# A change to a kernel

A Trainium2 kernel in Tile. Each change is traced through the code before it is run; then its result is given, and at the end why.

## The inputs

From the reference program:

~~~python
kernel_name = 'mk_sandwich_d2_jaxref_r8_be8f3e'
~~~

The reference program's inputs, by name, type and shape:

~~~text
L0_attn_x: float32 [4, 1024, 128]
L0_attn_Wqkv: float32 [384, 128]
L0_attn_Wout: float32 [128, 128]
L0_ffn_w_ln1: float32 [128]
L0_ffn_Wq: float32 [128, 1024]
L0_ffn_Wkva: float32 [128, 48]
L0_ffn_Wkvb: float32 [16, 512]
L0_ffn_Wo: float32 [1024, 128]
L0_ffn_w_ln2: float32 [128]
L0_ffn_Wgate: float32 [128, 8]
L0_ffn_expert_bias: float32 [8]
L0_ffn_Wg: float32 [8, 128, 64]
L0_ffn_Wu: float32 [8, 128, 64]
L0_ffn_Wd: float32 [8, 64, 128]
L0_ffn_sWg: float32 [1, 128, 64]
L0_ffn_sWu: float32 [1, 128, 64]
L0_ffn_sWd: float32 [1, 64, 128]
L1_attn_w_qkv: float32 [128, 384]
L1_ffn_U1: float32 [128, 32]
L1_ffn_V1: float32 [32, 512]
L1_ffn_b1: float32 [512]
L1_ffn_U2: float32 [512, 32]
L1_ffn_V2: float32 [32, 128]
L1_ffn_b2: float32 [128]
~~~

## The kernel

This version passes the check below.

~~~python
import math
from collections import deque
from contextlib import ExitStack
import concourse.bass as bass
import concourse.tile as tile
from concourse import mybir
from concourse._compat import with_exitstack
from concourse.masks import make_identity
F32 = mybir.dt.float32
AF = mybir.ActivationFunctionType
ALU = mybir.AluOpType
AX = mybir.AxisListType
PSUM = bass.MemoryType.PSUM
P = 128
B, T, D = 4, 1024, 128
NT = T // P
H = 16
NG = 4
DK = 8
EPS = 1e-5
E, I = 8, 64
R = 16
NEG = -1e30
LEAST = -3e38
LIGHT, SPARE, RING = range(3)
class Task:
    def __init__(self, gen, pieces=0):
        self.gen = gen
        self.left = pieces
        self.done = False
        self.kind = None
        self.ready = 0
    def look(self, step=0):
        if self.kind is None and not self.done:
            self.piece(step)
        return self.kind
    def piece(self, step=0):
        before, said = self.kind, next(self.gen, None)
        if before is not None:
            self.left = max(0, self.left - 1)
        if said is None:
            self.done = True
            return
        self.kind, wait = said if isinstance(said, tuple) else (said, 1 if before else 0)
        self.ready = step + wait
    def finish(self):
        while not self.done:
            self.piece()
def free_size(x):
    n = 1
    for d in x.shape[1:]:
        n *= d
    return n
class Metered:
    def __init__(self, engine, name, owed):
        self.engine, self.name, self.owed = engine, name, owed
    def __getattr__(self, op):
        call = getattr(self.engine, op)
        if not callable(call):
            return call
        def counted(*args, **kw):
            if self.name == "PE":
                moving = args[1] if op == "transpose" else kw["rhs"]
                weights = args[1] if op == "transpose" else kw["lhsT"]
                rows, cols = (-(-n // 32) / 4 for n in (weights.shape[0], free_size(weights)))
                n = 128 if op == "transpose" else 2 * free_size(moving)
                self.owed["PE"] += 0.833 * n * rows * cols
            elif self.name in self.owed:
                n = max(free_size(x) for x in (*args, *kw.values()) if hasattr(x, "shape"))
                self.owed[self.name] += 190 + n * (0.82 if self.name == "ACT" else 0.45 if op == "tensor_scalar" else 1.04)
            return call(*args, **kw)
        return counted
class MeteredCore:
    def __init__(self, nc):
        self.owed = {"PE": 0.0, "ACT": 0.0, "DVE": 0.0}
        self.tensor = Metered(nc.tensor, "PE", self.owed)
        self.scalar = Metered(nc.scalar, "ACT", self.owed)
        self.vector = Metered(nc.vector, "DVE", self.owed)
        self.gpsimd, self.sync = nc.gpsimd, nc.sync
    def pass_step(self):
        gone, self.owed["PE"] = self.owed["PE"], 0.0
        for e in ("ACT", "DVE"):
            self.owed[e] = min(max(0.0, self.owed[e] - gone - 400), 3000.0)
    def behind(self):
        return max(self.owed["ACT"], self.owed["DVE"]) - self.owed["PE"]
@with_exitstack
def sandwich(ctx: ExitStack, tc: tile.TileContext, a: dict, out: bass.AP):
    nc = MeteredCore(tc.nc)
    ET = mybir.EngineType
    ctx.enter_context(tc.manual_schedule(engines={ET.PE, ET.Activation, ET.DVE, ET.Pool, ET.SP}))
    const = ctx.enter_context(tc.tile_pool(name="const", bufs=1))
    pool1 = ctx.enter_context(tc.tile_pool(name="pool1", bufs=1))
    pool2 = ctx.enter_context(tc.tile_pool(name="pool2", bufs=2))
    pool3 = ctx.enter_context(tc.tile_pool(name="pool3", bufs=3))
    pool4 = ctx.enter_context(tc.tile_pool(name="pool4", bufs=4))
    pool6 = ctx.enter_context(tc.tile_pool(name="pool6", bufs=6))
    ps_s = ctx.enter_context(tc.tile_pool(name="ps_s", bufs=3, space=PSUM))
    ps_av = ctx.enter_context(tc.tile_pool(name="ps_av", bufs=1, space=PSUM))
    ps_m = ctx.enter_context(tc.tile_pool(name="ps_m", bufs=1, space=PSUM))
    def ctile(shape, name):
        return const.tile(shape, F32, tag=name, name=name)
    def load(shape, src, name):
        t = ctile(shape, name)
        nc.sync.dma_start(out=t, in_=src)
        return t
    def mtile(name):
        return ps_m.tile([P, 512], F32, tag="m", name=name)
    def rtile(name):
        return ps_s.tile([P, 2, 512], F32, tag="s", name=name)
    xs = []
    for b in range(B):
        xb = ctile([P, NT, D], f"x{b}")
        xs.append(xb)
        if b == 0:
            nc.sync.dma_start(out=xb, in_=a["L0_attn_x"][b].rearrange("(n p) d -> p n d", p=P))
    wqkv_n = pool2.tile([P, 4, D], F32, tag="ta", name="wqkv_n")
    nc.scalar.dma_start(out=wqkv_n[:, 0:3], in_=a["L0_attn_Wqkv"].rearrange("(s p) d -> p s d", p=P))
    nc.scalar.dma_start(out=wqkv_n[:, 3], in_=a["L0_attn_Wout"])
    for b in range(1, B):
        nc.sync.dma_start(out=xs[b], in_=a["L0_attn_x"][b].rearrange("(n p) d -> p n d", p=P))
    col = lambda v: v.rearrange("(p o) -> p o", o=1)
    stage = pool1.tile([P, 5 * 512], F32, tag="h", name="stage")
    wq = stage[:, 0 : H * 64]
    wkvb = stage[0:R, 1024 : 1024 + H * 32]
    wo_n = stage[:, 1536:2048].rearrange("p (g e) -> p g e", g=NG)
    w3_n = stage[:, 2048 : 2048 + 3 * D]
    nc.sync.dma_start(out=wq, in_=a["L0_ffn_Wq"])
    nc.sync.dma_start(out=wkvb, in_=a["L0_ffn_Wkvb"])
    wo_v = a["L0_ffn_Wo"].rearrange("(g j r) e -> j r g e", g=NG, j=4)
    for j in range(4):
        nc.sync.dma_start(out=wo_n[32 * j : 32 * j + 32], in_=wo_v[j, 0:32])
    nc.sync.dma_start(out=w3_n, in_=a["L1_attn_w_qkv"])
    wkva = load([P, 48], a["L0_ffn_Wkva"], "wkva")
    wln1 = load([P, 1], col(a["L0_ffn_w_ln1"]), "wln1")
    wln2 = load([P, 1], col(a["L0_ffn_w_ln2"]), "wln2")
    cos, sin = ctile([P, T], "cos"), ctile([P, T], "sin")
    for j in range(4):
        nc.sync.dma_start(out=cos[32 * j : 32 * j + 32], in_=a["rope_cos"][32:64])
        nc.sync.dma_start(out=sin[32 * j : 32 * j + 32], in_=a["rope_sin"][32:64])
    wgate = load([P, E], a["L0_ffn_Wgate"], "wgate")
    ebias = load([P, E], a["L0_ffn_expert_bias"].partition_broadcast(P), "ebias")
    wg = load([P, E, I], a["L0_ffn_Wg"].rearrange("e c i -> c e i"), "wg")
    wu = load([P, E, I], a["L0_ffn_Wu"].rearrange("e c i -> c e i"), "wu")
    wd = load([P, E // 2, D], a["L0_ffn_Wd"].rearrange("(q w) i c -> (w i) q c", w=2), "wd")
    swg = load([P, I], a["L0_ffn_sWg"][0], "swg")
    swu = load([P, I], a["L0_ffn_sWu"][0], "swu")
    swd = ctile([2 * I, D], "swd")
    for k in range(2):
        nc.sync.dma_start(out=swd[I * k : I * k + I], in_=a["L0_ffn_sWd"][0])
    u1, v1 = ctile([P, 2, 32], "u1"), ctile([64, 512], "v1")
    for k in range(2):
        nc.sync.dma_start(out=u1[:, k], in_=a["L1_ffn_U1"])
        nc.sync.dma_start(out=v1[32 * k : 32 * k + 32], in_=a["L1_ffn_V1"])
    b1 = load([P, 4], a["L1_ffn_b1"].rearrange("(f p) -> p f", p=P), "b1")
    u2 = load([P, 4, 32], a["L1_ffn_U2"].rearrange("(f p) r -> p f r", p=P), "u2")
    v2 = ctile([P, D], "v2")
    for k in range(4):
        nc.sync.dma_start(out=v2[32 * k : 32 * k + 32], in_=a["L1_ffn_V2"])
    b2 = load([P, D], a["L1_ffn_b2"].partition_broadcast(P), "b2")
    ident = ctile([P, P], "ident")
    make_identity(tc.nc, ident)
    one_rows = ctile([P, 4], "one_rows")
    nc.gpsimd.memset(one_rows, 0.0)
    nc.gpsimd.affine_select(
        out=one_rows, in_=one_rows, compare_op=ALU.not_equal, fill=1.0, base=-DK, pattern=[[-32, 4]],
        channel_multiplier=1,
    )
    one_row = ctile([P, 1], "one_row")
    nc.vector.tensor_reduce(one_row, one_rows, AX.X, ALU.add)
    minus_half = ctile([P, NT], "minus_half")
    nc.gpsimd.memset(minus_half, -0.5)
    no_max = ctile([4, P], "no_max")
    nc.gpsimd.memset(no_max, 0.0)
    w1 = ctile([P, 4, D], "w1")
    psw = mtile("psw")
    for s in range(4):
        nc.tensor.transpose(psw[:, s * P : (s + 1) * P], wqkv_n[:, s, :], ident)
    nc.scalar.copy(w1.rearrange("p s e -> p (s e)"), psw)
    cmask = ctile([P, P], "cmask")
    one_row2 = ctile([P, 1], "one_row2")
    tri = ctile([P, E, E], "tri")
    e_sel = ctile([32 + E, E, I], "e_sel")
    w2l = ctile([P, H, R], "w2l")
    w2r = ctile([P, H, 32], "w2r")
    w2o = ctile([P, 2, D], "w2o")
    wkl = ctile([P, 2, 64], "wkl")
    wkr = ctile([P, 2, 32], "wkr")
    w3 = ctile([P, 3, D], "w3")
    swapped = ctile([P, T], "swapped")
    strips = [ctile([P, 2, T], f"strips{i}") for i in range(3)]
    def clear(t):
        nc.gpsimd.memset(t, 0.0)
        nc.gpsimd.tensor_tensor(t[:, 1], t[:, 1], one_row.to_broadcast([P, T]), ALU.add)
    clear(strips[0])
    vs = [ctile([P, NT, H * (DK + 1) + 32 - DK - 1], f"vals{i}") for i in range(2)]
    def by_head(v, t):
        return v[:, t, 0 : H * (DK + 1)].rearrange("p t (h d) -> p t h d", h=H)
    def ones_behind(v):
        nc.gpsimd.memset(v, 0.0)
        for t in range(2):
            nc.gpsimd.memset(by_head(v, slice(4 * t, 4 * t + 4))[:, :, :, DK : DK + 1], 1.0)
    def prepare_weights():
        yield LIGHT
        nc.gpsimd.memset(cmask, 0.0)
        nc.gpsimd.affine_select(
            out=cmask, in_=cmask, compare_op=ALU.is_ge, fill=NEG, base=0, pattern=[[-1, P]], channel_multiplier=1
        )
        nc.gpsimd.memset(one_row2, 0.0)
        for j in range(2):
            nc.gpsimd.affine_select(
                out=one_row2, in_=one_row2, compare_op=ALU.not_equal, fill=1.0, base=-64 * j - R, pattern=[[0, 1]],
                channel_multiplier=1,
            )
        nc.gpsimd.memset(tri, 1.0)
        nc.gpsimd.affine_select(
            out=tri, in_=tri, compare_op=ALU.is_gt, fill=0.0, base=0, pattern=[[1, E], [-1, E]], channel_multiplier=0
        )
        nc.gpsimd.memset(e_sel, 0.0)
        for k in range(2):
            nc.gpsimd.affine_select(
                out=e_sel, in_=e_sel, compare_op=ALU.not_equal, fill=1.0, base=-32 * k, pattern=[[-1, E], [0, I]],
                channel_multiplier=1,
            )
        yield SPARE
        wq_h = wq.rearrange("p (h r) -> p h r", h=H)
        blocks = pool1.tile([P, NG, 4, R], F32, tag="attT", name="blocks")
        nc.gpsimd.memset(blocks, 0.0)
        psw = mtile("psw")
        for g in range(NG):
            nc.tensor.transpose(psw[:, R * g : R * g + R], wkvb[:, P * g : P * g + P], ident[0:R, 0:R])
        for j in range(4):
            rows = slice(32 * j, 32 * j + 32)
            nc.vector.tensor_copy(blocks[rows, :, j, :], psw[rows, 0 : NG * R].rearrange("p (g c) -> p g c", g=NG))
        yield SPARE
        wqn_T = pool1.tile([P, NG, P], F32, tag="y1", name="wqn_T")
        wqn = pool2.tile([P, NG, P], F32, tag="ta", name="wqn")
        for g in range(NG):
            nc.gpsimd.tensor_copy(wqn[:, g].rearrange("p (j r) -> p j r", j=4), wq_h[:, 4 * g : 4 * g + 4, 0:32])
        psw = mtile("psw")
        for g in range(NG):
            nc.tensor.transpose(psw[:, g * P : (g + 1) * P], wqn[:, g], ident)
        nc.vector.tensor_copy(wqn_T.rearrange("p g x -> p (g x)"), psw)
        yield SPARE
        nc.gpsimd.tensor_copy(w2r, wq_h[:, :, 32:64])
        psw = mtile("psw")
        for g in range(NG):
            nc.tensor.matmul(
                psw[:, 64 * g : 64 * g + 64], lhsT=wqn_T[:, g, :], rhs=blocks[:, g].rearrange("p j c -> p (j c)"),
                start=True, stop=True,
            )
        nc.vector.tensor_copy(w2l.rearrange("p h c -> p (h c)"), psw[:, 0 : H * R])
        yield SPARE
        psw = mtile("psw")
        for g in range(NG):
            nc.tensor.matmul(
                psw[64 * (g % 2) : 64 * (g % 2) + 64, (g // 2) * P : (g // 2 + 1) * P],
                lhsT=blocks[:, g].rearrange("p j c -> p (j c)"), rhs=wo_n[:, g, :], start=True, stop=True,
            )
        nc.vector.tensor_copy(w2o.rearrange("p s e -> p (s e)"), psw[:, 0 : 2 * D])
        yield LIGHT
        nc.gpsimd.memset(wkl, 0.0)
        for j in range(2):
            nc.gpsimd.tensor_copy(wkl[:, j, 0:R], wkva[:, 0:R])
            nc.gpsimd.tensor_copy(wkr[:, j], wkva[:, 16:48])
        yield LIGHT
        nc.gpsimd.tensor_copy(w3.rearrange("p s e -> p (s e)"), w3_n)
        nc.vector.tensor_scalar(swd, swd, 0.5, None, ALU.mult)
        nc.vector.tensor_scalar(u2, u2, 0.5, None, ALU.mult)
    def stats(src, mv, ts=range(NT)):
        for i in ts:
            yield LIGHT, 0 if i > ts[0] else 1
            st = pool3.tile([P, 6], F32, tag="st", name="st")
            nc.vector.bn_stats(st, src[:, i, :])
            nc.vector.bn_aggr(mv[:, i, :], st)
    def new_stats():
        return pool4.tile([P, NT, 2], F32, tag="mv", name="mv")
    def inv_root(v, tag="rs", ts=range(NT)):
        rs = pool4.tile([P, NT], F32, tag=tag, name="rs")
        t = slice(ts[0], ts[-1] + 1)
        nc.vector.tensor_scalar(rs[:, t], v[:, t], EPS, None, ALU.add)
        nc.gpsimd.tensor_tensor(rs[:, t], rs[:, t], minus_half[:, t], ALU.pow)
        return rs
    def scaled(dst, src, rs, mean=None, on_act=True, ts=range(NT)):
        for i in ts:
            yield LIGHT, 0 if i > ts[0] else 2
            if i == ts[0] and mean is not None and on_act:
                nb = pool4.tile([P, NT], F32, tag="nb", name="nb")
                t = slice(ts[0], ts[-1] + 1)
                nc.vector.scalar_tensor_tensor(nb[:, t], mean[:, t], -1.0, rs[:, t], ALU.mult, ALU.mult)
            o, x, r = dst[:, i, :], src[:, i, :], rs[:, i : i + 1]
            if not on_act:
                nc.vector.tensor_scalar(o, x, mean[:, i : i + 1], r, ALU.subtract, ALU.mult)
            elif mean is None:
                nc.scalar.activation(o, x, AF.Copy, scale=r)
            else:
                nc.scalar.activation(o, x, AF.Identity, bias=nb[:, i : i + 1], scale=r)
    def normed(dst, src, on_act=True, ts=range(NT)):
        mv = new_stats()
        yield from stats(src, mv, ts)
        rs = inv_root(mv[:, :, 1], ts=ts)
        yield from scaled(dst, src, rs, mv[:, :, 0], on_act, ts)
    def add_normed(b, y, on_act=True, cs=range(2), tag="xm"):
        yield LIGHT
        t = pool1.tile([P, NT, D], F32, tag=tag, name="ynorm")
        yield from normed(t, y, on_act, range(4 * cs[0], 4 * cs[-1] + 4))
        for c in cs:
            yield LIGHT
            half = slice(4 * c, 4 * c + 4)
            nc.gpsimd.tensor_tensor(xs[b][:, half], xs[b][:, half], t[:, half], ALU.add)
    def transposed(dst, srcs, weight=None):
        ps = rtile("ps_t")
        for i, src in enumerate(srcs):
            nc.tensor.transpose(ps[:, i // 4, (i % 4) * P : (i % 4 + 1) * P], src, ident)
        flat = ps.rearrange("p c x -> p (c x)")[:, 0 : P * len(srcs)]
        if weight is None:
            nc.scalar.copy(dst, flat)
        else:
            nc.scalar.activation(dst, flat, AF.Copy, scale=weight)
    def tiles(t):
        return [t[:, i, :] for i in range(NT)]
    def new_xT(name, tag="xT"):
        return pool2.tile([P, T], F32, tag=tag, name=name)
    def normed_transposed(b, xT, tag, on_act=True):
        yield LIGHT
        xn = pool1.tile([P, NT, D], F32, tag=tag, name="xn")
        yield from normed(xn, xs[b], on_act)
        yield RING, 1
        transposed(xT, tiles(xn))
    def product(w, xT, name):
        ps = rtile(name)
        n = w.shape[1]
        for c in range(2):
            nc.tensor.matmul(ps[0:n, c, :], lhsT=w, rhs=xT[:, 512 * c : 512 * c + 512], start=True, stop=True)
        return ps[0:n].rearrange("p c x -> p (c x)")
    def project(packed, w, xT, copy):
        yield RING, 1
        t = pool2.tile([P, T], F32, tag=f"packed{len(packed)}", name="packed")
        packed.append(t)
        copy(t, product(w, xT, "ps_p"))
    def spread8(n, packed, g):
        t = strips[n % 3]
        for half, src in enumerate(packed):
            for j in range(4):
                nc.sync.dma_start(
                    out=t[32 * j : 32 * j + DK, half, :], in_=src[32 * g + DK * j : 32 * g + DK * j + DK, :]
                )
        return t
    def values8(v, xT, w, copy):
        yield RING
        ps = rtile("ps_v")
        for i in range(NT):
            nc.tensor.matmul(
                ps[:, i // 4, (i % 4) * P : (i % 4 + 1) * P], lhsT=xT[:, i * P : (i + 1) * P], rhs=w,
                start=True, stop=True,
            )
        copy(
            by_head(v, slice(0, NT))[:, :, :, 0:DK],
            ps.rearrange("p c (t h d) -> p (c t) h d", t=4, h=H),
        )
    def head8(v, kt, h):
        return v[:, kt, (DK + 1) * h : (DK + 1) * h + 32]
    def negated_rows(mx, h, places):
        yield LIGHT
        neg = pool2.tile([P, 4, 4], F32, tag="neg", name="neg")
        nc.vector.tensor_reduce(neg, mx.rearrange("p t a j c -> p t (a j) c"), AX.X, ALU.max, negate=True)
        yield SPARE, 1
        ps = mtile("ps_n")
        nc.tensor.transpose(ps[0:16, 0:P], neg.rearrange("p q j -> p (q j)"), ident)
        nT = pool2.tile([16, P], F32, tag="nT", name="nT")
        nc.scalar.copy(nT, ps[0:16, 0:P])
        for q in range(4):
            at, j = slice((4 * h + q) * P, (4 * h + q + 1) * P), 4 * q
            for rows in places:
                n = rows.shape[0]
                nc.sync.dma_start(out=rows[:, at], in_=nT[j : j + n, :])
                j += n
    def out_projection(attT, w, c, evacuate):
        ps = mtile("ps_o")
        n = w.shape[1]
        for i in range(4):
            tok = slice(i * P, (i + 1) * P)
            for g in range(n):
                nc.tensor.matmul(
                    ps[:, i * P : (i + 1) * P], lhsT=attT[:, g, tok], rhs=w[:, g, :], start=g == 0, stop=g == n - 1
                )
        evacuate(c, ps.rearrange("p (i e) -> p i e", i=4))
    def to_tokens(num, dst, width):
        ps = mtile("ps_a")
        for i in range(4):
            nc.tensor.transpose(ps[:, i * P : (i + 1) * P], num[:, i * P : (i + 1) * P], ident)
        ps4 = ps.rearrange("p (i j r) -> p i j r", i=4, j=4)
        rec = pool2.tile([P, 4, 4], F32, tag="rec3", name="rec3")
        nc.vector.reciprocal(rec, ps4[:, :, :, width])
        nc.vector.tensor_tensor(
            dst.rearrange("p i (j d) -> p i j d", j=4), ps4[:, :, :, 0:width],
            rec.unsqueeze(3).to_broadcast([P, 4, 4, width]), ALU.mult,
        )
    step_now = [0]
    def strips_free(n):
        return 24 * (n - 2)
    class First:
        width, has_max, scale, pieces = DK, False, float(1.0 / math.sqrt(DK)), (21, 21)
        def __init__(self, b):
            self.b = b
            self.att_free = False
        def take_in(self):
            self.xT = new_xT("xT1")
            self.unit = {}
            yield from normed_transposed(self.b, self.xT, "xn", on_act=False)
            self.packed = []
            for s in range(2):
                yield from project(self.packed, w1[:, s], self.xT, nc.vector.tensor_copy)
            self.v = vs[self.b % 2]
            if self.b < 2:
                ones_behind(self.v)
            yield from values8(self.v, self.xT, w1[:, 2], nc.vector.tensor_copy)
        def prepare(self, g, n):
            yield LIGHT
            if 0 < n < 3:
                clear(strips[n])
            assert step_now[0] >= strips_free(n)
            self.unit[g] = spread8(n, self.packed, g)
        def rows(self, g, pp, jj):
            t = self.unit[g]
            r = slice(32 * (2 * pp + jj), 32 * (2 * pp + jj) + 32)
            return t[r, 0], t[r, 1]
        def values(self, g, kt, j):
            return head8(self.v, kt, 4 * g + j)
        def clip(self, o):
            nc.vector.tensor_scalar(o, o, float(math.exp(10.0)), float(math.exp(-10.0)), ALU.min, ALU.max)
        def result(self, g, h):
            if g == 0 and h == 0:
                self.att = pool2.tile([P, NT, D], F32, tag="y", name="att1")
            return self.att[:, 4 * h : 4 * h + 4, 32 * g : 32 * g + 32]
        def tail(self):
            b = self.b
            yield RING
            attT = pool1.tile([P, T], F32, tag="attT", name="att1T")
            transposed(attT, tiles(self.att))
            self.att_free = True
            yield RING, 1
            y = pool1.tile([P, NT, D], F32, tag="y1", name="y1")
            ps = rtile("ps_o")
            for i in range(NT):
                nc.tensor.matmul(
                    ps[:, i // 4, (i % 4) * P : (i % 4 + 1) * P], lhsT=attT[:, i * P : (i + 1) * P], rhs=w1[:, 3],
                    start=True, stop=True,
                )
            nc.vector.tensor_copy(y.rearrange("p n e -> p (n e)"), ps.rearrange("p c x -> p (c x)"))
            yield from add_normed(b, y, on_act=False)
    def roped(dst, w, xT):
        n = w.shape[1]
        rb = pool1.tile([P, T], F32, tag="rb", name="rb")
        nc.scalar.copy(rb[0:n], product(w, xT, "pa"))
        for o in range(2):
            nc.sync.dma_start(out=swapped[o:n:2, :], in_=rb[1 - o : n : 2, :])
        nc.vector.tensor_tensor(dst[0:n], rb[0:n], cos[0:n], ALU.mult)
        for c in range(2):
            yield LIGHT, 2 * (1 - c)
            cols = slice(512 * c, 512 * c + 512)
            nc.gpsimd.tensor_tensor(swapped[0:n, cols], swapped[0:n, cols], sin[0:n, cols], ALU.mult)
            nc.gpsimd.tensor_tensor(dst[0:n, cols], dst[0:n, cols], swapped[0:n, cols], ALU.add)
    class Second:
        width, has_max, scale, pieces = R, True, 0.125, (21, 75)
        def __init__(self, b):
            self.b = b
        def take_in(self):
            b = self.b
            self.att_free = False
            self.unit = {}
            yield LIGHT
            mv = self.mv = pool3.tile([P, NT, 2], F32, tag="mv2", name="mv2")
            yield from stats(xs[b], mv)
            rs = self.rs = inv_root(mv[:, :, 1], "rs2")
            yield LIGHT, 2
            ms = pool2.tile([P, NT], F32, tag="ms", name="ms")
            nc.vector.tensor_tensor(ms, rs, rs, ALU.mult)
            nc.vector.tensor_tensor(ms, ms, mv[:, :, 1], ALU.mult)
            r2 = inv_root(ms)
            yield LIGHT, 2
            nc.vector.tensor_tensor(r2, r2, rs, ALU.mult)
            xr = pool1.tile([P, NT, D], F32, tag="xn", name="xr")
            yield from scaled(xr, xs[b], r2, mv[:, :, 0])
            yield RING, 1
            self.xT = new_xT("xT2")
            transposed(self.xT, tiles(xr), wln1)
            yield SPARE, 1
            self.v = pool2.tile([P, NT, 32], F32, tag="v2", name="v2l")
            nc.gpsimd.memset(self.v[:, :, R : R + 1], 1.0)
            nc.gpsimd.memset(self.v[:, :, R + 1 : 32], 0.0)
            ps = mtile("ps_v2")
            for kt in range(NT):
                nc.tensor.matmul(
                    ps[:, kt * R : (kt + 1) * R], lhsT=self.xT[:, kt * P : (kt + 1) * P], rhs=wkva[:, 0:R],
                    start=True, stop=True,
                )
            nc.scalar.copy(self.v[:, :, 0:R], ps[:, 0 : NT * R].rearrange("p (t c) -> p t c", t=NT))
        def prepare(self, g, n):
            if g == 0:
                yield RING
                self.kT = pool2.tile([P, T], F32, tag="packed0", name="kT2")
                ps = product(wkl.rearrange("p j r -> p (j r)"), self.xT, "ps_l")
                nc.scalar.activation(self.kT, ps, AF.Identity, bias=one_row2)
                yield RING, 1
                rp = pool2.tile([P, T], F32, tag="packed1", name="rpk")
                yield from roped(rp, wkr.rearrange("p j r -> p (j r)"), self.xT)
                yield LIGHT, 2
                for j in range(2):
                    nc.sync.dma_start(out=self.kT[64 * j + 32 : 64 * j + 64], in_=rp[32 * j : 32 * j + 32])
            if g % 2 == 0:
                yield RING
                lat = self.lat = pool1.tile([P, T], F32, tag="lat", name="lat")
                nc.scalar.copy(lat, product(w2l[:, 4 * g : 4 * g + 8].rearrange("p h r -> p (h r)"), self.xT, "ps_l"))
            yield RING, 1
            rp = pool2.tile([P, T], F32, tag="packed1", name="rp")
            yield from roped(rp, w2r[:, 4 * g : 4 * g + 4].rearrange("p h r -> p (h r)"), self.xT)
            yield LIGHT, 2
            while step_now[0] < strips_free(n):
                yield LIGHT, 1
            t = self.unit[g] = strips[n % 3]
            nc.sync.dma_start(
                out=t[R:P:64].rearrange("o s (q c) -> o (s q) c", q=NT),
                in_=no_max[0:2].unsqueeze(1).to_broadcast([2, 2 * NT, P]),
            )
            for j in range(4):
                pp, at, h = j // 2, 64 * (j % 2), 4 * (g % 2) + j
                nc.sync.dma_start(out=t[at : at + R, pp, :], in_=self.lat[R * h : R * h + R, :])
                nc.sync.dma_start(out=t[at + 32 : at + 64, pp, :], in_=rp[32 * j : 32 * j + 32, :])
        def rows(self, g, pp, jj):
            r = slice(64 * jj, 64 * jj + 64)
            return self.unit[g][r, pp], self.kT[r]
        def values(self, g, kt, j):
            return self.v[:, kt, :]
        def clip(self, o):
            pass
        def negate(self, g, h, mx):
            return negated_rows(mx, h, [self.unit[g][R:P:64, pp] for pp in range(2)])
        def result(self, g, h):
            if g == 0 and h == 0:
                self.att = [pool2.tile([P, 4, H * R], F32, tag="y", name=f"att2{c}") for c in range(2)]
            return self.att[h][:, :, 64 * g : 64 * g + 64]
        def tail(self):
            b = self.b
            yield LIGHT
            x2 = pool1.tile([P, NT, D], F32, tag="y1", name="x2")
            yield from scaled(x2, xs[b], self.rs, self.mv[:, :, 0])
            def residual(c, ps):
                t = slice(4 * c, 4 * c + 4)
                nc.vector.tensor_tensor(x2[:, t, :], ps, x2[:, t, :], ALU.add)
            for c in range(2):
                yield RING
                attT = pool1.tile([P, 2, 512], F32, tag="attT", name="attT2")
                transposed(
                    attT.rearrange("p s x -> p (s x)"),
                    [self.att[c][:, i, s * P : (s + 1) * P] for s in range(2) for i in range(4)],
                )
                self.att_free = c == 1
                yield SPARE, 2
                out_projection(attT, w2o, c, residual)
            mv = new_stats()
            yield from stats(x2, mv)
            ms = pool2.tile([P, NT], F32, tag="ms", name="ms")
            nc.vector.tensor_tensor(ms, mv[:, :, 0], mv[:, :, 0], ALU.mult)
            nc.vector.tensor_tensor(ms, ms, mv[:, :, 1], ALU.add)
            rs = inv_root(ms)
            xr = pool1.tile([P, NT, D], F32, tag="xm", name="xr2")
            yield from scaled(xr, x2, rs)
            yield RING, 1
            xT = pool1.tile([P, T], F32, tag="xT4", name="xTe")
            transposed(xT, tiles(xr), wln2)
            combT = []
            yield from gates(xT, combT)
            h = pool1.tile([P, 5, 512], F32, tag="h", name="h")
            def gated(h, ps):
                th = pool2.tile([P, 512], F32, tag="ta", name="th")
                nc.scalar.activation(th, ps[:, 0, :], AF.Tanh, scale=0.5)
                sg = pool2.tile([P, 512], F32, tag="tb", name="sg")
                nc.vector.scalar_tensor_tensor(sg, th, 1.0, ps[:, 0, :], ALU.add, ALU.mult)
                nc.vector.tensor_tensor(h, sg, ps[:, 1, :], ALU.mult)
            yield RING, 1
            ps = rtile("pgu")
            for k, w in enumerate((swg, swu)):
                for c in range(2):
                    nc.tensor.matmul(
                        ps[I * c : I * c + I, k, :], lhsT=w, rhs=xT[:, 512 * c : 512 * c + 512], start=True, stop=True,
                        tile_position=(0, I * c),
                    )
            gated(h[:, 4, :], ps)
            for c in range(2):
                for pr in range(4):
                    both = lambda w: w[:, 2 * pr : 2 * pr + 2].rearrange("p e i -> p (e i)")
                    yield RING, 1
                    ps = rtile("pgu")
                    for k, w in enumerate((wg, wu)):
                        nc.tensor.matmul(
                            ps[:, k, :], lhsT=both(w), rhs=xT[:, 512 * c : 512 * c + 512], start=True, stop=True
                        )
                    gated(h[:, pr, :], ps)
                    if pr in (1, 3):
                        yield RING, 1
                        pc = rtile("pc")
                        for k in range(2):
                            r, e = slice(32 * k, 32 * k + E), 2 * (pr - 1 + k)
                            nc.tensor.matmul(
                                pc[:, k, :], lhsT=e_sel[r, e : e + 2].rearrange("p e i -> p (e i)"), rhs=combT[c][r],
                                start=True, stop=True,
                            )
                        nc.vector.tensor_tensor(h[:, pr - 1 : pr + 1, :], h[:, pr - 1 : pr + 1, :], pc, ALU.mult)
                yield SPARE, 1
                py = mtile("py")
                half = slice(I * c, I * c + I)
                toks = [slice(i * P, (i + 1) * P) for i in range(4)]
                for i, tok in enumerate(toks):
                    nc.tensor.matmul(py[:, tok], lhsT=h[half, 4, tok], rhs=swd[half], start=i == 0, stop=False)
                for i, tok in enumerate(toks):
                    for pr in range(4):
                        nc.tensor.matmul(
                            py[:, tok], lhsT=h[:, pr, tok], rhs=wd[:, pr, :], start=False, stop=i == 3 and pr == 3
                        )
                t = slice(4 * c, 4 * c + 4)
                nc.vector.tensor_tensor(
                    x2[:, t, :], py.rearrange("p (i e) -> p i e", i=4), x2[:, t, :], ALU.add
                )
            yield from add_normed(b, x2)
    def gates(xT, combT):
        yield SPARE, 1
        ps = mtile("ps_g")
        for i in range(NT):
            nc.tensor.matmul(
                ps[:, i * E : (i + 1) * E], lhsT=xT[:, i * P : (i + 1) * P], rhs=wgate, start=True, stop=True
            )
        g8 = lambda name: pool1.tile([P, NT, E], F32, tag=name, name=name)
        g1 = lambda name: pool1.tile([P, NT], F32, tag=name, name=name)
        over = lambda t: t.unsqueeze(2).to_broadcast([P, NT, E])
        lg = g8("lg")
        nc.vector.tensor_tensor(
            lg, ps[:, 0 : NT * E].rearrange("p (t e) -> p t e", t=NT),
            ebias.unsqueeze(1).to_broadcast([P, NT, E]), ALU.add,
        )
        yield LIGHT
        top = g1("top")
        nc.vector.tensor_reduce(top, lg, AX.X, ALU.max)
        nc.vector.tensor_tensor(lg, lg, over(top), ALU.subtract)
        pe = g8("pe")
        nc.scalar.activation(pe, lg, AF.Exp)
        yield LIGHT
        tot = g1("tot")
        nc.vector.tensor_reduce(tot, pe, AX.X, ALU.add)
        rtot = g1("rtot")
        nc.vector.reciprocal(rtot, tot)
        pr = g8("pr")
        nc.vector.tensor_tensor(pr, pe, over(rtot), ALU.mult)
        mine = pr.unsqueeze(3).to_broadcast([P, NT, E, E])
        other = pr.unsqueeze(2).to_broadcast([P, NT, E, E])
        gt = pool2.tile([P, NT, E, E], F32, tag="ta", name="gt")
        eq = pool2.tile([P, NT, E, E], F32, tag="tb", name="eq")
        nc.vector.tensor_tensor(gt, other, mine, ALU.is_gt)
        nc.vector.tensor_tensor(eq, other, mine, ALU.is_equal)
        yield LIGHT
        nc.vector.tensor_tensor(eq, eq, tri.unsqueeze(1).to_broadcast([P, NT, E, E]), ALU.mult)
        nc.vector.tensor_tensor(gt, gt, eq, ALU.add)
        rank = g8("rank")
        nc.vector.tensor_reduce(rank, gt, AX.X, ALU.add)
        yield LIGHT
        kept = g8("kept")
        nc.vector.tensor_scalar(kept, rank, 1.5, 0.5, ALU.is_lt, ALU.mult)
        nc.vector.tensor_tensor(kept, kept, pr, ALU.mult)
        two = g1("two")
        nc.vector.tensor_reduce(two, kept, AX.X, ALU.add)
        nc.vector.tensor_scalar(two, two, 2.0, None, ALU.mult)
        rtwo = g1("rtwo")
        nc.vector.reciprocal(rtwo, two)
        comb = pool1.tile([P, NT, 5, E], F32, tag="comb", name="comb")
        nc.vector.tensor_tensor(
            comb, kept.unsqueeze(2).to_broadcast([P, NT, 5, E]),
            rtwo.unsqueeze(2).unsqueeze(3).to_broadcast([P, NT, 5, E]), ALU.mult,
        )
        yield (RING, 1)
        ps = rtile("ps_ct")
        for i in range(NT):
            nc.tensor.transpose(
                ps[0 : 5 * E, i // 4, (i % 4) * P : (i % 4 + 1) * P], comb[:, i].rearrange("p c e -> p (c e)"), ident
            )
        for c in range(2):
            combT.append(pool2.tile([P, 512], F32, tag="pT", name="combT")[0 : 5 * E])
            nc.scalar.copy(combT[c], ps[0 : 5 * E, c, :])
    class Third:
        width, has_max, scale, pieces = DK, True, float(1.0 / math.sqrt(DK)), (21, 74)
        def __init__(self, b):
            self.b = b
            self.att_free = False
        def take_in(self):
            self.unit = {}
            self.xT = new_xT("xT3")
            yield from normed_transposed(self.b, self.xT, "xn")
            self.packed = []
            for s in range(2):
                yield from project(self.packed, w3[:, s], self.xT, nc.scalar.copy)
            self.v = vs[self.b % 2]
            yield from values8(self.v, self.xT, w3[:, 2], nc.scalar.copy)
        def prepare(self, g, n):
            yield LIGHT
            if n < 2 * B * NG + 3:
                clear(strips[n % 3])
            assert step_now[0] >= strips_free(n)
            t = spread8(n, self.packed, g)
            for j in range(4):
                nc.sync.dma_start(
                    out=t[32 * j + DK : 32 * j + DK + 1, 0].rearrange("o (q c) -> o q c", q=NT),
                    in_=no_max[j : j + 1].unsqueeze(1).to_broadcast([1, NT, P]),
                )
            self.unit[g] = t
        def rows(self, g, pp, jj):
            t = self.unit[g]
            r = slice(32 * (2 * pp + jj), 32 * (2 * pp + jj) + 32)
            return t[r, 0], t[r, 1]
        def values(self, g, kt, j):
            return head8(self.v, kt, 4 * g + j)
        def clip(self, o):
            pass
        def negate(self, g, h, mx):
            return negated_rows(mx, h, [self.unit[g][DK:P:32, 0]])
        def result(self, g, h):
            if g == 0 and h == 0:
                self.y = pool2.tile([P, NT, D], F32, tag="y", name="y3")
            return self.y[:, 4 * h : 4 * h + 4, 32 * g : 32 * g + 32]
        def tail(self, cs=range(2), beside=False):
            xm, xt, y1 = ("xn", "lat", "attT") if beside else ("xm", "xT4", "y1")
            b, ts = self.b, range(4 * cs[0], 4 * cs[-1] + 4)
            yield from add_normed(b, self.y, cs=cs, tag=xm)
            self.att_free = 1 in cs
            yield LIGHT
            xn = pool1.tile([P, NT, D], F32, tag=xm, name="xn4")
            yield from normed(xn, xs[b], ts=ts)
            yield RING, 1
            xT = pool1.tile([P, T], F32, tag=xt, name="xT4")
            transposed(xT[:, 512 * cs[0] : 512 * cs[-1] + 512], [xn[:, i, :] for i in ts])
            y = pool1.tile([P, NT, D], F32, tag=y1, name="y4")
            for c in cs:
                yield SPARE, 1
                ps = mtile("ps_r")
                w = u1.rearrange("p k r -> p (k r)")
                nc.tensor.matmul(ps[0:64, :], lhsT=w, rhs=xT[:, 512 * c : 512 * c + 512], start=True, stop=True)
                pT = pool2.tile([P, 512], F32, tag="pT", name="pT")
                nc.scalar.copy(pT[0:64], ps[0:64, :])
                for f in range(0, 4, 2):
                    yield RING, 1
                    if beside:
                        pair = pool2.tile([P, T], F32, tag=f"packed{f // 2}", name="h4")
                        h = [*h, pair[:, 0:512], pair[:, 512:T]] if f else [pair[:, 0:512], pair[:, 512:T]]
                        squares = pool1.tile([P, T], F32, tag="rb", name="sq")
                    elif f == 0:
                        h4 = pool1.tile([P, 5, 512], F32, tag="h", name="h4")
                        h = [h4[:, i, :] for i in range(4)]
                    ph = rtile("ph")
                    kept = []
                    for k in range(2):
                        r = slice(32 * k, 32 * k + 32)
                        w = v1[r, (f + k) * P : (f + k + 1) * P]
                        nc.tensor.matmul(ph[:, k, :], lhsT=w, rhs=pT[r], start=True, stop=True)
                    for k in range(2):
                        xb = pool2.tile([P, 512], F32, tag="num" if beside else "ta", name="xb")
                        nc.scalar.activation(xb, ph[:, k, :], AF.Identity, bias=b1[:, f + k : f + k + 1])
                        if beside:
                            sq = squares[:, 512 * k : 512 * k + 512]
                        else:
                            sq = pool2.tile([P, 512], F32, tag="tb", name="sq")
                        nc.scalar.activation(sq, ph[:, k, :], AF.Square, bias=b1[:, f + k : f + k + 1])
                        nc.gpsimd.tensor_scalar(sq, sq, 0.044715, 1.0, ALU.mult, ALU.add)
                        nc.gpsimd.tensor_tensor(sq, sq, xb, ALU.mult)
                        kept.append((sq, xb))
                    for k, (sq, xb) in enumerate(kept):
                        yield LIGHT, 2 * (1 - k)
                        nc.scalar.activation(sq, sq, AF.Tanh, scale=math.sqrt(2.0 / math.pi))
                        nc.vector.scalar_tensor_tensor(h[f + k], sq, 1.0, xb, ALU.add, ALU.mult)
                yield SPARE, 1
                pq = mtile("pq")
                for f in range(4):
                    r = slice(32 * f, 32 * f + 32)
                    nc.tensor.matmul(
                        pq[r, :], lhsT=u2[:, f, :], rhs=h[f], start=True, stop=True, tile_position=(0, 32 * f)
                    )
                qT = pool2.tile([P, 512], F32, tag="pT", name="qT4")
                nc.scalar.copy(qT, pq)
                yield SPARE, 1
                po = mtile("po")
                for i in range(4):
                    tok = slice(i * P, (i + 1) * P)
                    nc.tensor.matmul(po[:, tok], lhsT=qT[:, tok], rhs=v2, start=True, stop=True)
                nc.vector.tensor_tensor(
                    y[:, 4 * c : 4 * c + 4, :], po.rearrange("p (i e) -> p i e", i=4),
                    b2.unsqueeze(1).to_broadcast([P, 4, D]), ALU.add,
                )
            yield from add_normed(b, y, cs=cs, tag=xm)
            t = slice(ts[0], ts[-1] + 1)
            nc.sync.dma_start(out=out[b].rearrange("(n p) d -> p n d", p=P)[:, t], in_=xs[b][:, t])
    LEAD = 23
    EASY, LATE = 60, -6
    BEHIND = 1500
    def ahead(u):
        return (58, 53) if u.width == R else (48, 34) if u.has_max else (40, 10)
    layers = [[L(b) for b in range(B)] for L in (First, Second, Third)]
    units = [(layer[b], g) for layer in layers for b in range(B) for g in range(NG)]
    stages = [u for layer in layers for u in layer]
    inputs = [Task(u.take_in(), u.pieces[0]) for u in stages]
    prep = [Task(u.prepare(g, n), (9, 4, 5, 4)[g] if u.width == R else 1) for n, (u, g) in enumerate(units)]
    tails = [None] * len(stages)
    urgent, behind = deque(), deque()
    behind.append((150, Task(prepare_weights(), 7)))
    negated = {}
    def need_tail(k):
        while tails[k] is None or not tails[k].done:
            behind.popleft()[1].finish()
    def need_free(k):
        while not stages[k].att_free:
            behind[0][1].look(step_now[0])
            behind[0][1].piece(step_now[0])
            if behind[0][1].done:
                behind.popleft()
    def need_prep(n):
        for i in range(n + 1):
            if not prep[i].done:
                need_input(i // NG)
                prep[i].finish()
    def need_input(k):
        for i in range(k + 1):
            if not inputs[i].done:
                if i >= B:
                    need_tail(i - B)
                inputs[i].finish()
    def max_tiles(n):
        mx = {}
        for h in range(2):
            for c in range(h + 1):
                for qt in range(4 * h, 4 * h + 4)[:: -1 if c == h else 1]:
                    for pp in (1, 0):
                        yield n, h, qt, c, pp, mx
    def max_step(n, h, qt, c, pp, mx):
        u, g = units[n]
        need_prep(n)
        if h not in mx:
            mx[h] = pool2.tile([P, 4, 2, 2, h + 1], F32, tag=f"mx{h}", name="mx")
        w = min(512, (qt + 1) * P - 512 * c)
        ps = ps_s.tile([P, 2, 512], F32, tag="s", name="ps_q")
        for jj in range(2):
            q, k = u.rows(g, pp, jj)
            nc.tensor.matmul(
                ps[:, jj, 0:w], lhsT=q[:, qt * P : (qt + 1) * P], rhs=k[:, 512 * c : 512 * c + w],
                start=True, stop=True,
            )
        if c == h:
            diag = ps[:, :, w - P : w]
            nc.vector.tensor_tensor(diag, diag, cmask.unsqueeze(1).to_broadcast([P, 2, P]), ALU.add)
        nc.vector.tensor_reduce(mx[h][:, qt - 4 * h, pp, :, c], ps[:, :, 0:w], AX.X, ALU.max)
        if qt == 4 * h and c == h and pp == 0:
            negated[n, h] = Task(u.negate(g, h, mx[h]))
            urgent.append(negated[n, h])
    def after(task, gen):
        yield LIGHT, 2
        task.finish()
        yield from gen
    def products(n, h, kt, state, pts, q0):
        u, g = units[n]
        last = 4 * h + 3
        if kt == 0:
            state["acc"] = ps_av.tile([P, 512], F32, tag="av", name="av")
        acc = state["acc"]
        for j in range(4):
            nc.tensor.matmul(
                acc[32 * j : 32 * j + 32, q0:512], lhsT=u.values(g, kt, j), rhs=pts[j // 2][:, j % 2, q0:512],
                start=kt == 0, stop=kt == last, tile_position=(0, 32 * j),
            )
        if kt == last:
            num = pool2.tile([P, 512], F32, tag="num", name="num")
            nc.scalar.copy(num, acc)
            def back():
                yield SPARE, 2
                to_tokens(num, u.result(g, h), u.width)
            k = n // NG
            if g == 0 and h == 0 and k > 0:
                if u.width == R or stages[k - 1].width == R:
                    need_free(k - 1)
                elif k > 1:
                    need_free(k - 2)
            urgent.append(Task(back()))
            halves = k == len(stages) - 1
            if g == NG - 1 and (h == 1 or halves):
                gen, left = (u.tail((h,), h == 1), 37) if halves else (u.tail(), u.pieces[1])
                tails[k] = Task(after(urgent[-1], gen), left)
                behind.append((min(24 * NG * (k + 2) - 6, 24 * len(units)), tails[k]))
    def scores(n, h, kt, pps):
        u, g = units[n]
        q0 = max(0, kt * P - 512 * h)
        tiles = [ps_s.tile([P, 2, 512], F32, tag="s", name="ps_k") for pp in pps]
        for pp, ps in zip(pps, tiles):
            for jj in range(2):
                q, k = u.rows(g, pp, jj)
                nc.tensor.matmul(
                    ps[:, jj, q0:512], lhsT=k[:, kt * P : (kt + 1) * P], rhs=q[:, 512 * h + q0 : 512 * h + 512],
                    start=True, stop=True,
                )
        return tiles, q0
    def weigh(n, h, kt, ps, q0):
        u, g = units[n]
        pt = pool6.tile([P, 2, 512], F32, tag="pt", name="pt")
        nc.scalar.activation(pt[:, :, q0:512], ps[:, :, q0:512], AF.Exp, scale=u.scale)
        u.clip(pt[:, :, q0:512])
        if kt >= 4 * h:
            nc.gpsimd.affine_select(
                out=pt[:, :, q0 : q0 + P], in_=pt[:, :, q0 : q0 + P], compare_op=ALU.is_ge, fill=0.0, base=0,
                pattern=[[0, 2], [1, P]], channel_multiplier=-1,
            )
        return pt
    def pick(at, taken):
        step_now[0] = at
        fits = lambda t: t.look(at) not in taken and t.ready <= at and not t.done
        while urgent and urgent[0].done:
            urgent.popleft()
        for t in urgent:
            if not t.done and fits(t):
                return t
        found = []
        i = next((i for i, t in enumerate(prep) if not t.done), None)
        if i is not None and inputs[i // NG].done and at >= 24 * i - ahead(units[i][0])[0]:
            found.append((24 * i - ahead(units[i][0])[1], prep[i]))
        k = next((k for k, t in enumerate(inputs) if not t.done), None)
        if k is not None and at >= 24 * NG * (k - 1) and (k < B or tails[k - B] and tails[k - B].done):
            found.append((24 * NG * k - ahead(stages[k])[0], inputs[k]))
        while behind and behind[0][1].done:
            behind.popleft()
        if behind:
            before, late = 0, math.inf
            for due, t in behind:
                before += t.left if t is not behind[0][1] else 0
                late = min(late, due - 1.6 * before)
            found.append((late, behind[0][1]))
        found = [(due - at - 1.6 * t.left, n, t) for n, (due, t) in enumerate(found) if fits(t)]
        slack, _, t = min(found, default=(math.inf, 0, None))
        return t if slack < EASY and (slack < LATE or nc.behind() < BEHIND) else None
    def other_work(at, light=4):
        taken = set()
        nc.pass_step()
        while t := pick(at, taken):
            if t.kind == LIGHT:
                light -= 1
                if not light:
                    taken.add(LIGHT)
            else:
                taken.add(t.kind)
            t.piece(at)
    maxima = deque(
        (24 * n + i, m) for n in range(len(units)) if units[n][0].has_max for i, m in enumerate(max_tiles(n))
    )
    waiting = deque()
    def next_products(keep):
        if len(waiting) > keep:
            products(*waiting.popleft())
    at = 0
    for n, (u, g) in enumerate(units):
        need_prep(n)
        for h in range(2):
            if u.has_max and not negated[n, h].done:
                negated[n, h].finish()
            state = {}
            for kt in range(4 * h + 4):
                if not u.has_max:
                    (a0, a1), q0 = scores(n, h, kt, (0, 1))
                    pts = [weigh(n, h, kt, ps, q0) for ps in (a0, a1)]
                    next_products(1)
                    for _ in range(2):
                        at += 1
                        if maxima and maxima[0][0] <= at + LEAD:
                            max_step(*maxima.popleft()[1])
                else:
                    pts = []
                    for pp in range(2):
                        (ps,), q0 = scores(n, h, kt, (pp,))
                        pts.append(weigh(n, h, kt, ps, q0))
                        at += 1
                        if maxima and maxima[0][0] <= at + LEAD:
                            max_step(*maxima.popleft()[1])
                        if pp == 0 and u.width != R:
                            next_products(0)
                    if u.width == R:
                        next_products(0)
                other_work(at)
                waiting.append((n, h, kt, state, pts, q0))
    while waiting:
        products(*waiting.popleft())
    for t in urgent:
        t.finish()
    while behind:
        for due, t in list(behind):
            t.piece()
            if t.done:
                behind.remove((due, t))
_INS = [
    "L0_attn_x", "L0_attn_Wqkv", "L0_attn_Wout", "L0_ffn_w_ln1", "L0_ffn_Wq", "L0_ffn_Wkva", "L0_ffn_Wkvb",
    "L0_ffn_Wo", "L0_ffn_w_ln2", "L0_ffn_Wgate", "L0_ffn_expert_bias", "L0_ffn_Wg", "L0_ffn_Wu", "L0_ffn_Wd",
    "L0_ffn_sWg", "L0_ffn_sWu", "L0_ffn_sWd", "L1_attn_w_qkv", "L1_ffn_U1", "L1_ffn_V1", "L1_ffn_b1",
    "L1_ffn_U2", "L1_ffn_V2", "L1_ffn_b2",
]
def _rope_tables(np):
    freqs = np.float32(1.0) / np.float32(100000.0) ** (np.arange(0, 32, 2, dtype=np.float32) / np.float32(32))
    ang = np.outer(freqs, np.arange(T, dtype=np.float32)).astype(np.float32)
    cos, sin = np.ones((2, 64, T), np.float32), np.zeros((2, 64, T), np.float32)
    for o in range(2):
        cos[:, 32 + o :: 2] = np.cos(ang)
        sin[:, 32 + o :: 2] = np.sin(ang) if o else -np.sin(ang)
    return cos.reshape(P, T), sin.reshape(P, T)
def kernel(**inputs):
    import numpy as np
    import concourse.bacc as bacc
    from concourse.bass_utils import run_bass_kernel_spmd
    nc = bacc.Bacc("TRN2", target_bir_lowering=False, num_devices=1)
    given = {n: np.ascontiguousarray(inputs[n]) for n in _INS}
    given["rope_cos"], given["rope_sin"] = _rope_tables(np)
    arrays, aps = {}, {}
    for name, v in given.items():
        arrays[f"in_{name}_dram"] = v
        aps[name] = nc.dram_tensor(
            f"in_{name}_dram", v.shape, mybir.dt.from_np(v.dtype), kind="ExternalInput"
        ).ap()
    out = nc.dram_tensor("out_0_dram", (B, T, D), F32, kind="ExternalOutput").ap()
    with tile.TileContext(nc) as tc:
        sandwich(tc, aps, out)
    r = run_bass_kernel_spmd(nc, [arrays], core_ids=[0])
    return r.results[0]["out_0_dram"]
~~~

## The check

Each version is built for the chip and then run in the instruction-level simulator with its race detector on. The run must end, and the outputs must be finite and agree with the reference within bounds. A version can fail by a data race, a semaphore race, a deadlock, NaN or inf, wrong values, a read of memory that it has not written, or a refusal by the build. The simulator fills memory that was never written with NaN and refuses most reads of bytes that still belong to an earlier tile. Tile gives a tile its slot at its first write; tiles of one tag take their slots in the order in which the code first writes them, while other ready work may be reordered; a deadlock over slots is found when the kernel is built.

## Change 1, to the kernel above

~~~diff
--- before.py
+++ after.py
@@ -937,7 +937,7 @@
         found = [(due - at - 1.6 * t.left, n, t) for n, (due, t) in enumerate(found) if fits(t)]
         slack, _, t = min(found, default=(math.inf, 0, None))
         return t if slack < EASY and (slack < LATE or nc.behind() < BEHIND) else None
-    def other_work(at, light=4):
+    def other_work(at, light=2):
         taken = set()
         nc.pass_step()
         while t := pick(at, taken):
~~~

### Trace

1. The diff has one hunk: the default of `light` in `other_work` goes from 4 to 2. No shape, tag, bank or index is edited. What changes is how many LIGHT pieces each call emits, and so the program order of all background tasks and the first-write order of shared tags such as `xm`, `xT4`, `h`, `y1`, `pT`.

2. Budget. `light -= 1; if not light: taken.add(LIGHT)` now allows two LIGHT pieces per call. `other_work(at)` runs once per `kt`, and `at` rises by 2 per `kt`. A unit has 4+8=12 calls and a stage has 48. The ceiling drops from 192 to 96 LIGHT pieces per stage.

3. Can the strip asserts fail? `need_prep(n)` is forced from `max_step` at about 24n-23, or from the main loop at 24n. Both are above `strips_free(n)` = 24n-48. Voluntary picks start at 24n-48 (Third) or 24n-40 (First). The `while step_now[0] < strips_free(n)` loop in Second also ends under a forced finish. Closed.

4. Can Second read `w2l` or `wkl` too early? `inputs[4]` needs `tails[0]` done, by pick or by `need_tail(0)`. `prepare_weights` sits ahead of it in `behind` and is finished by the same poplefts. Closed by `behind.popleft()[1].finish()`.

5. Tag `y` (2 slots): `need_free(k - 1)` or `need_free(k - 2)` forces the transposes or reads before `result` allocates. `mv2` (3): input 7 starts no earlier than 576, while `need_free(4)` near 488 has already passed the `scaled` read of tail 4. Closed.

6. How long is a Third tail in calls? A bare yield waits 1, so it moves to the next call; runs with wait 0 go two per call. `after` takes 1. The first `add_normed` takes 1+4+4+2=11. The `xn4` part takes 1+4+4+1=10. Each c takes SPARE, RING, a LIGHT pair, RING, a LIGHT pair, SPARE, SPARE = 7, so 14. The last `add_normed` takes 11. The total is 47 calls with no contention. At light=4 each run of eight takes 2 calls, saving 8, for about 39.

7. What is available to tail 10? It is appended by `next_products(0)` in unit 44 at kt 0, before the call at 1058. Calls run from 1058 to 1152: 48. Against 47 needed there is one spare. In those calls, `negated_rows` LIGHT and SPARE pieces for the remaining units, eight `back` SPARE pieces and the Third `prepare` pieces compete, urgent ones first.

8. Does tail 10 even start at 1058? `behind[0]` must be done first. Tail 9 has the same 47 calls in stage 10, which it shares with input 11 (about 16 LIGHT for the norm, then RING pieces) and eight negations. A Second tail needs roughly 54 calls by the same count, so tail 7 also spills. `need_free(9)` in stage 11 forces tail 9 only as far as `self.att_free`, after its first `add_normed`; about 35 calls can remain. Tail 10 thus starts late and has many pieces left at 1152.

9. What happens at the end? `tails[11]` comes in two halves. Half 0 is appended near 1138 and half 1 in `while waiting: products(...)`. Then `while behind: for due, t in list(behind): t.piece()` takes one piece of each in turn. With tail 10 unfinished the list is [tail 10, half 0, half 1]. Half 1 has its own tags (`xn`, `lat`, `attT`), but tail 10 and half 0 both use `("xm", "xT4", "y1")` and `h`, from pool1 with `bufs=1`.

10. Do they collide? Half 0 runs `after`, the head, four stats, then four `scaled` pieces in rounds 7 to 10 writing its `xm` tile on ACT; its Pool add reads it in round 11. With tail 10 some 25 pieces from its end, its own `xm` tile is first written by `scaled` around round 9 or 10. That write needs half 0's `xm` released, which needs the Pool add, which needs half 0's later ACT pieces. Those stand behind tail 10's write in ACT order, fixed by `manual_schedule`; the Trainium skill (PSUM page) gives ScalarE a strict FIFO queue. This is a cycle. Further back, tail 10's live `xm`, `xT4` or `h` meets half 0's first writes similarly. A leftover of a few pieces would escape.

11. Could another failure come first? The slot cycle is found during the build, before any simulation. Values would otherwise be unchanged, since the guards of steps 3 and 4 hold and Tile tracks the `xs` and `strips` dependencies.

12. Weighing: the halved budget leaves tail 10 unfinished when the interleaving drain begins, and two tasks then alternate over single-slot tags. The exact leftover depends on `pick`, but step 8 makes it large. The forecast is a slot deadlock.

Verdict before the run: it deadlocks (chance of passing: 21 in 100).

### Result

The version deadlocked.

~~~text
DeadlockException: Deadlock detected!
Tile xn4_18939 (needed by I-18991, InstActivation from kernel.py::71) is waiting for a slot of tag 'xm' of pool 'pool1' (bufs=1); all of that tag's slots are held by ynorm_18908.
If the tiles on a line above must be live at the same time, raise bufs= for their tag or give some of them another tag.
  line 1025, in kernel: with tile.TileContext(nc) as tc:
~~~

## Trying a fix

Steps 9 and 10 found this fault: `xn4_18939` waits for the one slot of tag `xm` in `pool1` (bufs=1) that `ynorm_18908` holds, likely across tail 10 and half 0. A repair can finish every older tail before the drain alternates the two halves.

~~~diff
--- before.py
+++ after.py
@@ -990,4 +990,6 @@
     for t in urgent:
         t.finish()
+    while len(behind) > 2:
+        behind.popleft()[1].finish()
     while behind:
         for due, t in list(behind):
~~~

Only the two halves of the last tail now alternate. They differ in `xm`, `xT4`, `y1` and `h`, and share `pT` with two slots for one live tile each, and `mv`, `rs` and `nb` with four. Tail 10 ends first, in program order. The new risk is that both halves start in step, which the earlier version may not have had, or that an earlier place hides a second cycle. The slot counts make both unlikely. Chance of passing: 88 in 100.

The patched version passed the check.

The run confirms that finishing the older tails before the alternation removes the deadlock at `light=2`, and that the two halves can alternate; the patched version was not run on a chip. It does not show which tails collided or how many pieces were left. The patch cures the fault for the check and gives up alternating older tails with half 1, which has its own `xm`. Separate tags for half 0 are another place.

## Why change 1 failed

The deciding rule is one slot per tag, taken at first write, under the engine order that `manual_schedule` fixes; it comes from the code and the check text. A round-robin drain is safe only where the tasks in it do not hold one single-slot tag against each other. Before the change nothing enforced that: `light=4` left the earlier tail done, or far enough on, when the drain began.

On a chip. The build stops while the instructions are being ordered, so no program exists and nothing reaches a chip.

The trace in hindsight. Steps 9 and 10 decided it: the round-robin drain, the shared single-slot tags and the ACT order. Step 6 has a false rule and false figures. `LIGHT` is 0 and the code has `1 if before else 0`, so a bare yield waits 1 only after a SPARE or RING piece; after a LIGHT piece it waits 0 and can run in the same call. With no contention the tail takes 44 calls at `light=2`, not 47: 10 up to the end of the first `add_normed`, with the piece of `after` among them, then 10, 14 and 10. There are six runs of eight (three norms, `stats` and `scaled` each), which save 12 calls at `light=4`, and the head of the `xn4` part then fits in the call of the two adds before it, so `light=4` gives 31 calls, not 39. Step 7's "one spare" is also false: the first call only looks at the task, and `yield LIGHT, 2` in `after` makes it ready at the next one, so 47 of the 48 calls are usable, and against the 44 needed three are spare. Step 8 repeats the 47 for tail 9, and its "roughly 54 calls" for a Second tail recounts to 46. Its amount of leftover work, and the 25 pieces of step 10, were guesses. Step 10's rounds are wrong as well. The first `piece()` only reaches the `yield` of `after`, so half 0 scales in rounds 8 to 11 and its Pool add comes in round 12. The last `add_normed` of tail 10 has 19 pieces, so with 25 left its first `xm` write falls in round 16, not 9 or 10, after half 0's `ynorm` has had its add. With that leftover the collision is the other one: half 0's `xn4` write in round 18 meets tail 10's `ynorm`. The message shows an `xn4` write waiting on a `ynorm`, on the tag and by the mechanism that step 10 named.

To carry over. When a change lowers the rate at which background tasks are emitted, count the calls one task needs against those available before the final drain, and check whether tasks drained in turn share a single-slot tag under a fixed engine order.
